# A change to a kernel

A Trainium2 kernel in Tile for eight cores. Each change is traced through the code before it is run; then its result is given, and at the end why.

## The inputs

From the reference program:

~~~python
kernel_name = 'mk_adaln_d1_jaxref_r8_02c83b'
~~~

The reference program's inputs, by name, type and shape, before any split over the cores:

~~~text
L0_attn_x: bfloat16 [2, 512, 512]
L0_attn_wq: bfloat16 [512, 4096]
L0_attn_wk: bfloat16 [512, 1024]
L0_attn_wv: bfloat16 [512, 1024]
L0_attn_wo: bfloat16 [4096, 512]
L0_ffn_w12: bfloat16 [1024, 512]
L0_ffn_b12: bfloat16 [1024]
L0_ffn_w3: bfloat16 [512, 512]
L0_ffn_b3: bfloat16 [512]
L0_c: bfloat16 [2, 512]
L0_wmod: bfloat16 [512, 3072]
~~~

## The kernel

This version passes the check below.

~~~python
from contextlib import ExitStack
import numpy as np
import ml_dtypes
import concourse.bass as bass
import concourse.tile as tile
from concourse import mybir
from concourse.libnrt import (
    CoreAddress,
    get_dma_mask_from_physical,
    logical_to_physical_core_id,
)
BF = mybir.dt.bfloat16
F32 = mybir.dt.float32
ACT = mybir.ActivationFunctionType
OP = mybir.AluOpType
AX = mybir.AxisListType
ENG = mybir.EngineType
GROUP = ("core_b", "hbm")
ORDER = """
K0@0 K1@1 rawK0 gb m2K0 Q0@2 m1K0 rawK1 m2K1 Q3@0 m1K1 rawQ0 g1Q0 m2Q0 Q1@1 rawQ3 m2Q3 da0 Q2@2 m1Q3 rawQ1 db0 m2Q1
da2 Q7@0 m1Q1 rawQ2 db2 m2Q2 Q6@1 m1Q2 rawQ7 da1 m2Q7 S020@0 db1 Q4@2 rawQ6 tt020 g1Q7 m2Q6 ex020 m1Q6 S013@1 S023@2
S033@0 tt013 rawQ4 da4 Q5@0 tt023 ex013 db4 tt033 ex023 g1Q4 S032@1 m2Q4 S030@2 rawQ5 tt032 V3@1 ex033 g1Q5 S031@0
m2Q5 S012@1 tt030 V0@2 ve3 ex032 tt031 da3 S132@2 ex030 V2@0 rp032 db3 tt132 S022@0 ex031 pn032 tt012 S133@2 tt022
S021@1 pn033 ve0 ex132 rp030 tt021 S010@0 V1@1 pn030 tt010 ex022 tt133 pn031 S110@1 S130@0 ve2 rp022 ex021 tt110
S131@2 go Xtr pn022 T030@0 tt130 ve1 ex133 pn023 S121@1 rp020 tt131 S111@0 T031@1 pn020 ex130 tt111 S011@2 M@2 pn021
rp132 te030 ex131 pn132 te031 ex111 S112@0 T020@0 pn133 rp130 tt011 ex010 T021@1 tt112 pn131 W03@0 ex110 tt121 Ma
pn130 te021 ex012 rp110 te020 S113@2 S100@0 ex011 pn110 T131@1 rp012 pn111 tt113 oe03 T130@0 rp010 te131 pn013 Mag
S120@1 ex112 pn012 S123@2 te130 W02@1 ex113 pn010 tt123 pn011 ex121 W13@0 rp112 tt100 pn112 tt120 ex123 pn113 rc121 Mb
S101@2 oe02 S122@0 Msg S103@1 pn121 T010@1 Mm oe13 T110@0 tt101 ex120 Mtr tt103 tt122 S001@2 S102@1 O3@2 ex103 rc123
rc120 te010 pn123 ex122 tt001 pn120 ex100 rc103 rc122 te110 ex101 pn122 ex001 rc100 rc101 tt102 S000@0 pn103 S002@2
T120@1 tt000 ex102 pn100 rc001 tt002 W11@1 pn101 ex000 rc102 te120 pn001 ex002 S003@1 T121@0 pn102 oe11 W01@0 tt003
rc002 te121 ex003 pn002 T100@1 rc000 W12@1 oe01 pn000 rc003 te100 pn003 W10@0 oe12 T000@0 O1@0 oe10 te000 pm3 snd3 G1
W00@1 G4 O2@0 oe00 G3 G0 G2 pm1 O0a@2 pm2 snd1 snd2 O0b@1 pm0 snd0 pm0b snd0b
"""
SWAP_BY_DMA = ('K0', 'K1', 'Q0', 'Q1', 'Q2', 'Q3', 'Q4', 'Q5', 'Q6', 'Q7')
NT = 512
HD = 128
def input_shard_spec():
    return {
        "L0_attn_x": ("core_a", None, None),
        "L0_attn_wq": (None, GROUP),
        "L0_attn_wk": (None, GROUP),
        "L0_attn_wv": (None, GROUP),
        "L0_attn_wo": (GROUP, None),
        "L0_c": ("core_a", None),
        "L0_ffn_w12": (("core_a", "core_b", "hbm"), None),
        "L0_ffn_w3": (("core_a", "core_b", "hbm"), None),
    }
def _rope_tables():
    theta, factor, hi_ff, lo_ff, orig = 500000.0, 8.0, 4.0, 1.0, 1024
    inv = 1.0 / theta ** (np.arange(0, HD, 2, dtype=np.float64) / HD)
    wavelen = 2.0 * np.pi / inv
    low_wl, high_wl = orig / lo_ff, orig / hi_ff
    smooth = (orig / wavelen - lo_ff) / (hi_ff - lo_ff)
    scaled = np.where(wavelen > low_wl, inv / factor, inv)
    mid = (wavelen <= low_wl) & (wavelen >= high_wl)
    scaled = np.where(mid, (1 - smooth) * inv / factor + smooth * inv, scaled).astype(np.float32)
    freqs = np.arange(NT, dtype=np.float32)[:, None] * scaled[None, :]
    cos, sin = np.cos(freqs).T, np.sin(freqs).T
    cos_t = np.concatenate([cos, cos], axis=0)
    sin_t = np.concatenate([sin, -sin], axis=0)
    return cos_t.astype(ml_dtypes.bfloat16), sin_t.astype(ml_dtypes.bfloat16)
def kernel(tc, ins, outs):
    nc = tc.nc
    x_d = ins["L0_attn_x"]
    wq_d, wk_d, wv_d, wo_d = (ins["L0_attn_w" + n] for n in "qkvo")
    w12_d, b12_d, w3_d, b3_d = (ins["L0_ffn_" + n] for n in ("w12", "b12", "w3", "b3"))
    c_d, wmod_d = ins["L0_c"], ins["L0_wmod"]
    out_d = outs[0]
    pid = nc.sync.partition_id()
    cos_np, sin_np = _rope_tables()
    eye = np.eye(128, dtype=ml_dtypes.bfloat16)
    tri = np.where(np.tril(np.ones((128, 128), dtype=bool)), 0.0, -1e30).astype(ml_dtypes.bfloat16)
    ca_np = np.concatenate([eye, np.roll(eye, 64, axis=1)], axis=1)
    cb_np = np.concatenate([cos_np, sin_np, tri], axis=1)
    ca_d = nc.inline_tensor(ca_np, name="consts_a")
    cb_d = nc.inline_tensor(cb_np, name="consts_b")
    with ExitStack() as st:
        cp = st.enter_context(tc.sbuf_pool(name="const", bufs=1))
        wp = st.enter_context(tc.sbuf_pool(name="work", bufs=3))
        psum = st.enter_context(tc.psum_pool(name="psum", bufs=1))
        early = ExitStack()
        ep = early.enter_context(tc.sbuf_pool(name="prologue", bufs=1))
        early.enter_context(tc.manual_schedule(engines={ENG.PE, ENG.SP, ENG.DVE, ENG.Activation, ENG.Pool}))
        def bank(kind, slot, name):
            if kind == "t":
                return psum.tile([128, 1024], BF, name=name, tag=f"t{slot}")
            return psum.tile([128, 512], F32, name=name, tag=f"{kind}{slot}")
        wz = cp.tile([128, 512], BF, name="wz")
        nc.vector.memset(wz[:], 0.0)
        def warm(n, slot):
            t = bank("s", slot, "warm")
            for _ in range(n):
                nc.tensor.matmul(t[:], lhsT=wz[:, 0:128], rhs=wz[:], start=True, stop=True)
        c_sb = cp.tile([128, 4], BF, name="c_sb")
        nc.gpsimd.dma_start(out=c_sb[:], in_=c_d[0].rearrange("(p k) -> p k", k=4))
        x_sb = ep.tile([128, 4, 512], BF, name="x_sb")
        for t, q in ((0, nc.sync), (1, nc.scalar), (2, nc.sync), (3, nc.sync)):
            q.dma_start(out=x_sb[:, t, :], in_=x_d[0][t * 128 : (t + 1) * 128, :])
        consts_a = cp.tile([128, 256], BF, name="consts_a")
        nc.scalar.dma_start(out=consts_a[:], in_=ca_d[:, :])
        ident, perm = consts_a[:, 0:128], consts_a[:, 128:256]
        wmod = ep.tile([128, 4, 1024], BF, name="wmod")
        wmod_v = wmod_d.rearrange("(p k) n -> p k n", k=4)
        for j, q in ((0, nc.sync), (1, nc.scalar)):
            q.dma_start(out=wmod[:, :, j * 512 : (j + 1) * 512], in_=wmod_v[:, :, j * 512 : (j + 1) * 512])
        w12_sb = ep.tile([128, 512], BF, name="w12_sb")
        nc.sync.dma_start(out=w12_sb[:], in_=w12_d[:, :])
        w3_sb = ep.tile([64, 512], BF, name="w3_sb")
        nc.sync.dma_start(out=w3_sb[:], in_=w3_d[:, :])
        wk = cp.tile([128, 4, 256], BF, name="wk")
        nc.sync.dma_start(out=wk[:], in_=wk_d.rearrange("(k p) n -> p k n", p=128))
        cs = cp.tile([128, 1024], BF, name="cs")
        nc.sync.dma_start(out=cs[:], in_=cb_d[:, 0:1024])
        cos_t, sin_t = cs[:, 0:512], cs[:, 512:1024]
        wq = [cp.tile([128, 4, 512], BF, name=f"wq{j}") for j in range(2)]
        wq_v = wq_d.rearrange("(k p) n -> p k n", p=128)
        nc.sync.dma_start(out=wq[0][:], in_=wq_v[:, :, 0:512])
        mask = cp.tile([128, 512], BF, name="mask")
        nc.gpsimd.memset(mask[:, 0:384], 0.0)
        nc.sync.dma_start(out=mask[:, 384:512], in_=cb_d[:, 1024:1152])
        wv = cp.tile([128, 4, 256], BF, name="wv")
        nc.sync.dma_start(out=wv[:], in_=wv_d.rearrange("(k p) n -> p k n", p=128))
        nc.sync.dma_start(out=wq[1][:], in_=wq_v[:, :, 512:1024])
        blk = pid % 4
        wmb = cp.tile([128, 4, 4, 128], BF, name="wmb")
        wo = cp.tile([128, 8, 512], BF, name="wo")
        b12 = cp.tile([128, 1024], BF, name="b12")
        nc.gpsimd.memset(b12[:], 0.0)
        b3 = cp.tile([128, 512], BF, name="b3")
        xm = cp.tile([128, 512], BF, name="xm")
        def load_gate_weights():
            nc.gpsimd.memset(wmb[0:1, 0, 0, 0:1], 0.0)
            for j, sec in enumerate((2, 5, 3, 4)):
                nc.sync.dma_start(out=wmb[:, :, j, :], in_=wmod_v[:, :, bass.ds(blk * 128 + sec * 512, 128)])
        def load_output_weights():
            nc.gpsimd.memset(wo[0:1, 0, 0:1], 0.0)
            nc.sync.dma_start(out=wo[:], in_=wo_d.rearrange("(h p) n -> p h n", p=128))
            nc.sync.dma_start(out=b12[0:1, :], in_=b12_d[:].unsqueeze(0))
            nc.sync.dma_start(out=b3[:], in_=b3_d[:].unsqueeze(0).broadcast_to([128, 512]))
            nc.sync.dma_start(out=xm[:], in_=x_d[0][bass.ds(blk * 128, 128), :])
        halves = cp.tile([128, 4], F32, name="halves")
        nc.gpsimd.memset(halves[:], -0.5)
        ones = cp.tile([128, 128], BF, name="ones")
        nc.gpsimd.memset(ones[:], 1.0)
        mean = cp.tile([128, 128], BF, name="mean")
        nc.gpsimd.memset(mean[:], 1.0 / 128)
        gath = [cp.tile([128, 2, 3, 256], BF, name=f"gath{p}") for p in range(2)]
        gath4 = cp.tile([128, 512], BF, name="gath4")
        stats = cp.tile([128, 4, 6], F32, name="stats")
        mv = cp.tile([128, 4, 2], F32, name="mv")
        rstd = cp.tile([128, 4], F32, name="rstd")
        xh = ep.tile([128, 4, 512], BF, name="xh")
        th = cp.tile([128, 4], F32, name="th")
        ch = cp.tile([128, 4], F32, name="ch")
        sc = cp.tile([128, 4], BF, name="sc")
        scb = cp.tile([128, 4, 128], BF, name="scb")
        mod1 = cp.tile([128, 8], F32, name="mod1")
        def rstd_pair(t0, between):
            for t in (t0, t0 + 1):
                nc.vector.bn_aggr(mv[:, t, :], stats[:, t, :])
            between()
            nc.vector.tensor_scalar(rstd[:, t0 : t0 + 2], mv[:, t0 : t0 + 2, 1], 1e-5, None, OP.add)
            nc.gpsimd.tensor_tensor(rstd[:, t0 : t0 + 2], rstd[:, t0 : t0 + 2], halves[:, 0:2], OP.pow)
        def normalize(t):
            nc.vector.tensor_scalar(xh[:, t, :], x_sb[:, t, :], mv[:, t, 0:1], rstd[:, t : t + 1], OP.subtract, OP.mult)
        mod_ps = {}
        def mod_cols(slot, base):
            t = mod_ps[slot] = bank("mm", slot // 4, "mod_ps")
            for j in range(4):
                for k in range(4):
                    nc.tensor.matmul(
                        t[:, j : j + 1],
                        lhsT=wmod[:, k, base + j * 128 : base + (j + 1) * 128],
                        rhs=sc[:, k : k + 1],
                        start=(k == 0),
                        stop=(k == 3),
                    )
        pts = [bank("t", j, "hT_ps") for j in range(2)]
        def transpose_x(t):
            for k in range(4):
                nc.tensor.transpose(
                    pts[k // 2][:, (k % 2) * 512 + t * 128 : (k % 2) * 512 + (t + 1) * 128], xh[:, t, k * 128 : (k + 1) * 128], ident
                )
        warm(14, 0)
        nc.vector.bn_stats(stats[:, 0, :], x_sb[:, 0, :])
        nc.vector.bn_stats(stats[:, 1, :], x_sb[:, 1, :])
        nc.vector.bn_stats(stats[:, 2, :], x_sb[:, 2, :])
        nc.scalar.activation(out=th[:], in_=c_sb[:], func=ACT.Tanh, scale=0.5)
        rstd_pair(0, lambda: nc.vector.tensor_scalar(ch[:], c_sb[:], 0.5, None, OP.mult))
        nc.vector.bn_stats(stats[:, 3, :], x_sb[:, 3, :])
        rstd_pair(2, lambda: nc.vector.scalar_tensor_tensor(sc[:], th[:], 1.0, ch[:], OP.add, OP.mult))
        nc.scalar.activation(out=scb[:], in_=sc[:].unsqueeze(2).broadcast_to([128, 4, 128]), func=ACT.Copy)
        for t in range(4):
            normalize(t)
        transpose_x(0)
        mod_cols(4, 512)
        for t in (1, 2, 3):
            transpose_x(t)
        mod_cols(0, 0)
        nc.vector.tensor_scalar(mod1[:, 4:8], mod_ps[4][:, 0:4], 1.0, None, OP.add)
        nc.vector.tensor_copy(out=mod1[:, 0:4], in_=mod_ps[0][:, 0:4])
        hT = [cp.tile([128, 512], BF, name=f"hT{k}") for k in range(4)]
        for k in range(4):
            src = pts[k // 2][:, (k % 2) * 512 : (k % 2 + 1) * 512]
            if k < 2:
                nc.vector.tensor_scalar(hT[k][:], src, mod1[:, 4 + k : 5 + k], mod1[:, k : k + 1], OP.mult, OP.add)
            else:
                nc.scalar.activation(out=hT[k][:], in_=src, func=ACT.Identity, scale=mod1[:, 4 + k : 5 + k], bias=mod1[:, k : k + 1])
        mine_w = cp.tile([128, 768], BF, name="mine_w")
        wt_bank = bank("mm", 2, "wT_ps")[:].bitcast(BF)
        wt_ps = [wt_bank[:, 0:512], wt_bank[:, 512:1024]]
        for k in range(4):
            nc.tensor.transpose(wt_ps[0][:, k * 128 : (k + 1) * 128], w12_sb[:, k * 128 : (k + 1) * 128], ident)
        for k in range(4):
            nc.tensor.transpose(wt_ps[1][:, k * 64 : (k + 1) * 64], w3_sb[:, k * 128 : (k + 1) * 128], ident[0:64, 0:64])
        nc.vector.tensor_copy(out=mine_w[:, 0:512], in_=wt_ps[0])
        nc.vector.tensor_scalar(mine_w[:, 512:768], wt_ps[1][:, 0:256], 0.5, None, OP.mult)
        early.close()
        lp = st.enter_context(tc.sbuf_pool(name="late", bufs=1))
        st.enter_context(tc.manual_schedule(engines={ENG.PE, ENG.SP, ENG.DVE, ENG.Activation, ENG.Pool}))
        pairs = (("K0", "Q0"), ("Q1", "Q2"), ("K1", "Q3"), ("Q4", "Q5"), ("Q6", "Q7"))
        qk = cp.tile([128, 10, 512], BF, name="qk")
        slot_of = {h: 2 * g + j for g, pair in enumerate(pairs) for j, h in enumerate(pair)}
        qT = [qk[:, slot_of[f"Q{h}"], :] for h in range(8)]
        kT = [qk[:, slot_of[f"K{h}"], :] for h in range(2)]
        v_sb = [cp.tile([128, 256], BF, name=f"v{t}") for t in range(4)]
        op = {}
        live = {}
        def define(name):
            def wrap(fn):
                op[name] = fn
                return fn
            return wrap
        m2_pair = {}
        def swap_add(g, a, b):
            nc.gpsimd.dma_start(out=qk[a : a + 64, 2 * g : 2 * g + 2, :], in_=m2_pair[g][b : b + 64, :, :], accum_op=OP.add)
        for g in range(5):
            op[f"da{g}"] = lambda g=g: swap_add(g, 0, 64)
            op[f"db{g}"] = lambda g=g: swap_add(g, 64, 0)
        def head(h, dst, w, col, scale):
            @define(h)
            def _(slot):
                acc = live["acc" + h] = bank("mm", slot, "qk_ps")
                for k in (0, 2, 1, 3):
                    nc.tensor.matmul(acc[:], lhsT=w[:, k, col : col + 128], rhs=hT[k][:], start=(k == 0), stop=(k == 3))
            @define("raw" + h)
            def _():
                raw = live["raw" + h] = wp.tile([128, 512], BF, name="raw", tag="raw", bufs=4)
                nc.scalar.activation(out=raw[:], in_=live["acc" + h][:], func=ACT.Copy, scale=scale)
            def times_cos(eng):
                m1 = dst
                if h not in SWAP_BY_DMA:
                    m1 = live["m1" + h] = wp.tile([128, 512], BF, name="m1", tag="m1", bufs=4)
                eng.tensor_tensor(m1[:], live["raw" + h][:], cos_t, OP.mult)
            op["m1" + h] = lambda: times_cos(nc.vector)
            op["g1" + h] = lambda: times_cos(nc.gpsimd)
            @define("m2" + h)
            def _():
                g, j = divmod(slot_of[h], 2)
                if g not in m2_pair:
                    m2_pair[g] = wp.tile([128, 2, 512], BF, name="m2", tag="m2", bufs=3)
                live["m2" + h] = m2_pair[g][:, j, :]
                nc.vector.tensor_mul(live["m2" + h], live["raw" + h][:], sin_t)
            @define("F" + h)
            def _(slot):
                r = live["r" + h] = bank("mm", slot, "rope_ps")
                nc.tensor.matmul(r[:], lhsT=ident, rhs=live["m1" + h][:], start=True, stop=False)
                nc.tensor.matmul(r[:], lhsT=perm, rhs=live["m2" + h], start=False, stop=True)
            @define("re" + h)
            def _():
                nc.scalar.activation(out=dst[:], in_=live["r" + h][:], func=ACT.Copy)
        for kv in range(2):
            head(f"K{kv}", kT[kv], wk, kv * 128, HD ** -0.5)
        for h in range(8):
            head(f"Q{h}", qT[h], wq[h // 4], (h % 4) * 128, 1.0)
        def v_block(t):
            @define(f"V{t}")
            def _(slot):
                acc = live[f"V{t}"] = bank("mm", slot, "v_ps")
                for k in range(4):
                    nc.tensor.matmul(
                        acc[:, 0:256], lhsT=hT[k][:, t * 128 : (t + 1) * 128], rhs=wv[:, k, :], start=(k == 0), stop=(k == 3)
                    )
            @define(f"ve{t}")
            def _():
                nc.scalar.activation(out=v_sb[t][:], in_=live[f"V{t}"][:, 0:256], func=ACT.Copy)
        for t in range(4):
            v_block(t)
        oT = {}
        def scores(kv, i, hh):
            n = (i + 1) * 128
            key = f"{kv}{i}{hh}"
            pair, col = f"{kv}{i}{hh // 2}", slice(hh % 2, hh % 2 + 1)
            @define("S" + key)
            def _(slot):
                s = live["s" + key] = bank("s", slot, "s_ps")
                nc.tensor.matmul(s[:, 0:n], lhsT=qT[kv * 4 + hh][:, i * 128 : n], rhs=kT[kv][:, 0:n], start=True, stop=True)
            @define("tt" + key)
            def _():
                sm = live["sm" + key] = wp.tile([128, n], F32, name="sm", tag=f"sm{i}", bufs=(8, 6, 4, 3)[i])
                nm = live["nm" + key] = wp.tile([128, 1], F32, name="nm", tag="nm", bufs=32)
                nc.vector.tensor_tensor_reduce(
                    out=sm[:],
                    in0=live["s" + key][:, 0:n],
                    in1=mask[:, 512 - n : 512],
                    scale=-1.0,
                    scalar=3e38,
                    op0=OP.add,
                    op1=OP.min,
                    accum_out=nm[:],
                )
            @define("ex" + key)
            def _():
                p = live["p" + key] = wp.tile([128, n], BF, name="p", tag=f"p{i}", bufs=8)
                if "ssum" + pair not in live:
                    live["ssum" + pair] = wp.tile([128, 2], F32, name="ssum", tag="ssum", bufs=16)
                nc.scalar.activation(
                    out=p[:], in_=live["sm" + key][:], func=ACT.Exp, bias=live["nm" + key][:], scale=-1.0, accum_out=live["ssum" + pair][:, col]
                )
            def recip(cols):
                if "rs" + pair not in live:
                    live["rs" + pair] = wp.tile([128, 2], F32, name="rs", tag="rs", bufs=16)
                nc.vector.reciprocal(live["rs" + pair][:, cols], live["ssum" + pair][:, cols])
            op["rc" + key] = lambda: recip(col)
            op["rp" + key] = lambda: recip(slice(0, 2))
            @define("pn" + key)
            def _():
                q = live["pn" + key] = wp.tile([128, n], BF, name="pn", tag=f"pn{i}", bufs=8)
                nc.gpsimd.tensor_scalar(q[:], live["p" + key][:], live["rs" + pair][:, col], 1.0, OP.mult, OP.mult)
        def turn(kv, i, g):
            key = f"{kv}{i}{g}"
            m = min(2, i + 1 - 2 * g)
            @define("T" + key)
            def _(slot):
                pt = live["pt" + key] = bank("t", slot, "pT_ps")
                for j in range(m):
                    c0 = (2 * g + j) * 128
                    for hh in range(4):
                        nc.tensor.transpose(
                            pt[:, j * 512 + hh * 128 : j * 512 + (hh + 1) * 128], live[f"pn{kv}{i}{hh}"][:, c0 : c0 + 128], ident
                        )
            def evacuate(on_act):
                pT = live["pT" + key] = wp.tile([128, m * 512], BF, name="pT", tag=f"pT{m}", bufs=4)
                if on_act:
                    nc.scalar.activation(out=pT[:], in_=live["pt" + key][:, 0 : m * 512], func=ACT.Copy)
                else:
                    nc.vector.tensor_copy(out=pT[:], in_=live["pt" + key][:, 0 : m * 512])
            op["te" + key] = lambda: evacuate(False)
            op["ta" + key] = lambda: evacuate(True)
        def weigh(kv, i):
            @define(f"W{kv}{i}")
            def _(slot):
                acc = live[f"o{kv}{i}"] = bank("mm", slot, "o_ps")
                for j in range(i + 1):
                    pT = live[f"pT{kv}{i}{j // 2}"]
                    off = (j % 2) * 512
                    nc.tensor.matmul(
                        acc[:], lhsT=v_sb[j][:, kv * 128 : (kv + 1) * 128], rhs=pT[:, off : off + 512], start=(j == 0), stop=(j == i)
                    )
            @define(f"oe{kv}{i}")
            def _():
                o = oT[kv, i] = wq[kv][:, i, :]
                nc.scalar.activation(out=o, in_=live[f"o{kv}{i}"][:], func=ACT.Copy)
        for kv in range(2):
            for i in range(4):
                for hh in range(4):
                    scores(kv, i, hh)
                for g in range((i + 2) // 2):
                    turn(kv, i, g)
                weigh(kv, i)
        recv = [cp.tile([128, 4, 256], BF, name=f"recv{h}") for h in range(2)]
        wT = cp.tile([128, 8, 768], BF, name="wT")
        gall = cp.tile([128, 8, 512], BF, name="gall")
        cc = st.enter_context(
            tc.collective(replica_groups=[list(range(8))], shared_outs=[recv[0][:], recv[1][:], *(g[:] for g in gath), gath4[:], wT[:], gall[:]], sems=9)
        )
        sem_w, sem_m, sem_r0, sem_r1, *sems_y = cc.sems
        @define("Xtr")
        def _():
            cc.remote_dma_broadcast_einops(wT[:], mine_w[:], remote_sem=sem_w, repeat="R p f -> S p R f")
            cc.wait_inc(sem_w, 16, acquire=[wT[:]])
        gm = lp.tile([128, 4, 512], BF, name="gm")
        mine_g = cp.tile([128, 512], BF, name="mine_g")
        sgn = cp.tile([128, 256], F32, name="sgn")
        mag = cp.tile([128, 256], F32, name="mag")
        @define("M")
        def _(slot):
            g_ps = live["M"] = bank("mm", slot, "g_ps")
            for k in range(4):
                nc.tensor.matmul(g_ps[:], lhsT=scb[:, k, :], rhs=wmb[:, k, :, :], start=(k == 0), stop=(k == 3))
        op["gb"] = load_gate_weights
        op["go"] = load_output_weights
        op["Msg"] = lambda: nc.vector.tensor_scalar(sgn[:], live["M"][:, 0:256], 0.0, 0.5, OP.is_ge, OP.subtract)
        op["Ma"] = lambda: nc.scalar.activation(out=mine_g[:, 256:384], in_=live["M"][:, 256:384], func=ACT.Copy)
        op["Mb"] = lambda: nc.vector.tensor_scalar(mine_g[:, 384:512], live["M"][:, 384:512], 1.0, None, OP.add)
        op["Mag"] = lambda: nc.scalar.activation(out=mag[:], in_=live["M"][:, 0:256], func=ACT.Abs, scale=2.0)
        op["Mm"] = lambda: nc.vector.scalar_tensor_tensor(mine_g[:, 0:256], mag[:], 0.5, sgn[:], OP.max, OP.mult)
        @define("Mtr")
        def _():
            cc.remote_dma_broadcast_einops(gall[:], mine_g[:], remote_sem=sem_m, repeat="R p f -> S p R f")
            cc.wait_inc(sem_m, 16, acquire=[gall[:]])
            nc.sync.dma_start(out=gm[:], in_=gall[:].rearrange("p (b r) n -> p b r n", b=2)[:, bass.ds(pid // 4, 1), :, :])
        def send(arm, to, out_ap, in_ap, sem):
            me = arm.logical % 8
            phys = logical_to_physical_core_id(arm.logical - me + to, arm.node_id_4)
            dst = CoreAddress.from_physical(phys)
            cc.remote_dma(
                out_ap,
                in_ap,
                remote_sem=sem,
                pid=dst.pnc,
                routing_id=dst.rid,
                dma_engine_mask=get_dma_mask_from_physical(arm.pa.phys, phys),
            )
        def project_out(i, name, c0, w, kind):
            part = live[f"part{i}"]
            @define("O" + name)
            def _(slot):
                acc = live["O" + name] = bank(kind, slot, "pj_ps")
                for kv in range(2):
                    for h in range(4):
                        nc.tensor.matmul(
                            acc[:, 0:w],
                            lhsT=oT[kv, i][:, h * 128 : (h + 1) * 128],
                            rhs=wo[:, kv * 4 + h, c0 : c0 + w],
                            start=(kv == 0 and h == 0),
                            stop=(kv == 1 and h == 3),
                        )
        def gate_and_send(i, name, src, c0, w):
            part = live[f"part{i}"]
            @define("pm" + name)
            def _():
                nc.vector.tensor_mul(
                    part[:, c0 : c0 + w].rearrange("p (s n) -> p s n", n=128),
                    live["O" + src][:, 0:w].rearrange("p (s n) -> p s n", n=128),
                    gm[:, c0 // 128 : (c0 + w) // 128, 0:128],
                )
            @define("snd" + name)
            def _():
                for arm in tc.SwitchCoreId([ENG.Pool], n=128):
                    me = arm.logical % 8
                    for p in range(c0 // 256, (c0 + w) // 256):
                        send(arm, (me & 4) | i, recv[p][:, me % 4, :], part[:, p * 256 : (p + 1) * 256], (sem_r0, sem_r1)[p])
        for i in range(4):
            live[f"part{i}"] = lp.tile([128, 512], BF, name=f"part{i}")
        for i in range(1, 4):
            project_out(i, str(i), 0, 512, "mm" if i > 1 else "s")
            gate_and_send(i, str(i), str(i), 0, 512)
        project_out(0, "0a", 0, 256, "s")
        project_out(0, "0b", 256, 256, "s")
        gate_and_send(0, "0", "0a", 0, 256)
        gate_and_send(0, "0b", "0b", 256, 256)
        V = nc.vector
        gb3 = lp.tile([128, 512], F32, name="gb3")
        w3g = lp.tile([128, 4, 8, 64], BF, name="w3g")
        gb = gm[:, :, 128:256]
        def fold_gate(m):
            nc.vector.tensor_tensor(
                w3g[:, m, :, :].rearrange("p (s r) n -> p s r n", s=4),
                wT[:, :, 512 + m * 64 : 512 + (m + 1) * 64].rearrange("p (s r) n -> p s r n", s=4),
                gb.rearrange("p s (r n) -> p s r n", r=2),
                OP.mult,
            )
        op["G0"] = lambda: V.tensor_tensor(gb3[:].rearrange("p (s n) -> p s n", s=4), gb, b3[:].rearrange("p (s n) -> p s n", s=4), OP.mult)
        for m in range(4):
            op[f"G{m + 1}"] = lambda m=m: fold_gate(m)
        for tok in ORDER.split():
            name, _, slots = tok.partition("@")
            op[name](*slots)
        x1 = [bank("mm", q, "rs_ps") for q in (2, 1)]
        uv = [bank("mm", 0, "f_ps")]
        filler = bank("s", 0, "filler")
        uv += [bank("s", q, "f_ps") for q in (2, 1)]
        pt = [bank("t", q, "h2_ps")[:].bitcast(F32) for q in range(2)]
        uv.append(filler)
        def bias(q):
            for m in range(2):
                r = q * 2 + m
                nc.tensor.matmul(uv[q][:, m * 128 : (m + 1) * 128], lhsT=b12[:, r * 128 : (r + 1) * 128], rhs=ones[:], start=(m == 0), stop=False)
        for p in range(2):
            nc.tensor.matmul(x1[p][:, 0:256], lhsT=ident, rhs=xm[:, p * 256 : (p + 1) * 256], start=True, stop=False)
        for p in range(2):
            cc.wait_inc((sem_r0, sem_r1)[p], 64, acquire=[recv[p][:]])
            for s in range(4):
                nc.tensor.matmul(x1[p][:, 0:256], lhsT=ident, rhs=recv[p][:, s, :], start=False, stop=(s == 3))
        for q in range(4):
            bias(q)
        for p in range(2):
            for j in range(2):
                nc.tensor.matmul(
                    pt[p][:, j * 128 : (j + 1) * 128], lhsT=gm[:, 2 * p + j, 256:384], rhs=mean[:], start=(j == 0), stop=False
                )
        for _ in range(10):
            nc.tensor.matmul(uv[3][:, 0:256], lhsT=wz[:, 0:128], rhs=wz[:, 0:256], start=False, stop=False)
        stats2 = lp.tile([128, 2, 6], F32, name="stats2")
        mv2 = cp.tile([128, 2], F32, name="mv2")
        rstd2 = cp.tile([128, 1], F32, name="rstd2")
        for p in range(2):
            nc.vector.bn_stats(stats2[:, p, :], x1[p][:, 0:256])
        nc.vector.bn_aggr(mv2[:], stats2[:])
        nc.vector.tensor_scalar(rstd2[:], mv2[:, 1:2], 1e-5, None, OP.add)
        nc.gpsimd.tensor_tensor(rstd2[:], rstd2[:], halves[:, 0:1], OP.pow)
        xc = [lp.tile([128, 256], F32, name=f"xc{p}") for p in range(2)]
        for p in range(2):
            nc.vector.scalar_tensor_tensor(
                xc[p][:].rearrange("p (s n) -> p s n", n=128),
                x1[p][:, 0:256].rearrange("p (s n) -> p s n", n=128),
                mv2[:, 0:1],
                gm[:, 2 * p : 2 * p + 2, 384:512],
                OP.subtract,
                OP.mult,
            )
        xh2 = [lp.tile([128, 256], BF, name=f"xh2_{p}") for p in range(2)]
        h2T = [lp.tile([128, 256], BF, name=f"h2T{p}") for p in range(2)]
        nc.vector.tensor_scalar(xh2[0][:], xc[0][:], rstd2[:], None, OP.mult)
        nc.vector.tensor_scalar(xh2[1][:], xc[1][:], rstd2[:], None, OP.mult)
        for p in range(2):
            for j in range(2):
                nc.tensor.matmul(
                    pt[p][:, j * 128 : (j + 1) * 128], lhsT=xh2[p][:, j * 128 : (j + 1) * 128], rhs=ident, start=False, stop=(j == 1)
                )
        nc.vector.tensor_copy(out=h2T[0][:], in_=pt[0][:, 0:256])
        nc.scalar.activation(out=h2T[1][:], in_=pt[1][:, 0:256], func=ACT.Copy)
        xb = [lp.tile([128, 256], F32, name=f"xb{p}") for p in range(2)]
        for p in range(2):
            nc.vector.tensor_add(xb[p][:], gb3[:, p * 256 : (p + 1) * 256], x1[p][:, 0:256])
        for q in range(4):
            for m in range(2):
                for k in range(4):
                    nc.tensor.matmul(
                        uv[q][:, m * 128 : (m + 1) * 128],
                        lhsT=wT[:, q * 2 + m, k * 128 : (k + 1) * 128],
                        rhs=h2T[k // 2][:, (k % 2) * 128 : (k % 2 + 1) * 128],
                        start=False,
                        stop=(m == 1 and k == 3),
                    )
        tg = [lp.tile([128, 256], F32, name=f"tg{q}") for q in range(2)]
        sg = [lp.tile([128, 256], F32, name=f"sglu{q}") for q in range(2)]
        x4 = [lp.tile([128, 256], BF, name=f"x4_{q}") for q in range(2)]
        for q in range(2):
            nc.scalar.activation(out=tg[q][:], in_=uv[q][:, 0:256], func=ACT.Tanh, scale=0.5)
            nc.vector.scalar_tensor_tensor(sg[q][:], tg[q][:], 1.0, uv[q][:, 0:256], OP.add, OP.mult)
        for q in range(2):
            nc.vector.tensor_mul(x4[q][:], sg[q][:], uv[2 + q][:, 0:256])
        y = lp.tile([128, 512], BF, name="y")
        y_ps = [bank("mm", q, "y_ps") for q in (2, 1)]
        for p in range(2):
            for m in range(4):
                nc.tensor.matmul(
                    y_ps[p][:, 0:256],
                    lhsT=x4[m // 2][:, (m % 2) * 128 : (m % 2 + 1) * 128],
                    rhs=w3g[:, m, p * 4 : (p + 1) * 4, :],
                    start=(m == 0),
                    stop=(m == 3),
                )
            nc.vector.tensor_add(y[:, p * 256 : (p + 1) * 256], y_ps[p][:, 0:256], xb[p][:])
        def half(p):
            return y[:, p * 256 : (p + 1) * 256]
        for p in range(2):
            for arm in tc.SwitchCoreId([ENG.Pool], n=128):
                me = arm.logical % 8
                if me in (1, 2, 3):
                    send(arm, 0, gath[p][:, 0, me - 1, :], half(p), sems_y[p])
                elif me > 4 and p == 1:
                    for h in range(2):
                        send(arm, 0, gath[h][:, 1, me - 5, :], half(h), sems_y[2 + h])
                elif me == 4 and p == 1:
                    send(arm, 0, gath4[:], y[:], sems_y[4])
                elif me == 0:
                    cc.wait_inc(sems_y[p], 3 * 16, acquire=[gath[p][:, 0, :, :]])
                    if p == 1:
                        for h in range(2):
                            cc.wait_inc(sems_y[2 + h], 3 * 8, acquire=[gath[h][:, 1, :, :]])
                        cc.wait_inc(sems_y[4], 8, acquire=[gath4[:]])
        out_v = out_d.rearrange("b (s p) d -> p b s d", p=128)
        def store(p, b):
            nc.sync.dma_start(out=out_v[:, b, 1:4, p * 256 : (p + 1) * 256], in_=gath[p][:, b, :, :])
        with tc.If(pid == 0):
            store(0, 0)
            store(0, 1)
            nc.sync.dma_start(out=out_v[:, 0, 0, :], in_=y[:])
            store(1, 0)
            store(1, 1)
            nc.sync.dma_start(out=out_v[:, 1, 0, :], in_=gath4[:])
~~~

## The check

Each version is built for the chip and then run in the instruction-level simulator with its race detector on. The run must end, and the outputs must be finite and agree with the reference within bounds. A version can fail by a data race, a semaphore race, a deadlock, NaN or inf, wrong values, a read of memory that it has not written, or a refusal by the build. The simulator fills memory that was never written with NaN and refuses most reads of bytes that still belong to an earlier tile. Tile gives a tile its slot at its first write; tiles of one tag take their slots in the order in which the code first writes them, while other ready work may be reordered; a deadlock over slots is found when the kernel is built.

## Change 1, to the kernel above

~~~diff
--- before.py
+++ after.py
@@ -373,9 +373,10 @@
         wT = cp.tile([128, 8, 768], BF, name="wT")
         gall = cp.tile([128, 8, 512], BF, name="gall")
         cc = st.enter_context(
-            tc.collective(replica_groups=[list(range(8))], shared_outs=[recv[0][:], recv[1][:], *(g[:] for g in gath), gath4[:], wT[:], gall[:]], sems=9)
+            tc.collective(replica_groups=[list(range(8))], shared_outs=[recv[0][:], recv[1][:], *(g[:] for g in gath), gath4[:], wT[:], gall[:]], sems=10)
         )
-        sem_w, sem_m, sem_r0, sem_r1, *sems_y = cc.sems
+        sem_w, sem_m, sem_r0, sem_r1, sem_sent, *sems_y = cc.sems
+        sent = [0] * 128
         @define("Xtr")
         def _():
             cc.remote_dma_broadcast_einops(wT[:], mine_w[:], remote_sem=sem_w, repeat="R p f -> S p R f")
@@ -405,13 +406,16 @@
             me = arm.logical % 8
             phys = logical_to_physical_core_id(arm.logical - me + to, arm.node_id_4)
             dst = CoreAddress.from_physical(phys)
+            mask = get_dma_mask_from_physical(arm.pa.phys, phys)
+            sent[arm.logical] += bin(mask).count("1")
             cc.remote_dma(
                 out_ap,
                 in_ap,
                 remote_sem=sem,
                 pid=dst.pnc,
                 routing_id=dst.rid,
-                dma_engine_mask=get_dma_mask_from_physical(arm.pa.phys, phys),
+                dma_engine_mask=mask,
+                local_sem=sem_sent,
             )
         def project_out(i, name, c0, w, kind):
             part = live[f"part{i}"]
@@ -573,6 +577,9 @@
                         for h in range(2):
                             cc.wait_inc(sems_y[2 + h], 3 * 8, acquire=[gath[h][:, 1, :, :]])
                         cc.wait_inc(sems_y[4], 8, acquire=[gath4[:]])
+                if p == 1:
+                    sources = [live[f"part{i}"][:] for i in range(4)] + [y[:]]
+                    cc.wait_inc(sem_sent, sent[arm.logical], acquire_for_writing=sources, block_collective=True)
         out_v = out_d.rearrange("b (s p) d -> p b s d", p=128)
         def store(p, b):
             nc.sync.dma_start(out=out_v[:, b, 1:4, p * 256 : (p + 1) * 256], in_=gath[p][:, b, :, :])
~~~

### Trace

1. The hunks, in the diff's order.
 - Hunk 1: `sems=9` becomes `sems=10`. The unpack gains `sem_sent` ahead of `*sems_y`, and a host-side list `sent = [0] * 128` is added.
 - Hunk 2: `send` binds `mask`, adds its bit count to `sent[arm.logical]`, and passes `local_sem=sem_sent`. Every `remote_dma` out of `part0..3` and `y` is touched.
 - Hunk 3: in the final `SwitchCoreId` arms, at `p == 1`, a wait on `sem_sent` for `sent[arm.logical]` is added, with `acquire_for_writing` over four parts and `y`, and `block_collective=True`.
 - No tile, tag, PSUM bank or shape changes.

2. Semaphore unpacking. Could an index shift leave `sems_y` short? Before, 9 minus 4 names gave five. Now `sem_w, sem_m, sem_r0, sem_r1, sem_sent` take five of ten, and five remain. The uses are `sems_y[p]` (0, 1), `sems_y[2 + h]` (2, 3) and `sems_y[4]`. All exist and none coincides with `sem_sent`. One more semaphore is needed out of the 256 on the core, of which some are reserved. Closed.

3. Name scope. `sent` and `sem_sent` are bound before `send` is defined, and `send` is first called from `op[name](*slots)` in the ORDER loop, later still. `sent[arm.logical] += ...` mutates a list element, so no `nonlocal` is needed. `SwitchCoreId(..., n=128)` gives logical numbers 0 to 127, so the list length fits. `bin(mask)` needs an integer-like mask; the name `dma_engine_mask` agrees with that, but the helper's body is left out.

4. Which sends are traced before the final wait reads the count? ORDER contains `snd3`, `snd1`, `snd2`, `snd0` and `snd0b`, each once.
 - `snd1..3` have c0=0 and w=512, so `range(0, 2)` gives two sends each.
 - `snd0` has `range(0, 1)` and `snd0b` has `range(1, 2)`, one send each.
 - Each arm therefore issues 3*2+1+1 = 8 sends of parts. Every destination is `(me & 4) | i`, in the same group of four, the core itself included for one i.

5. Increments per send, against constants in the passing code. `cc.wait_inc((sem_r0, sem_r1)[p], 64, ...)` covers four senders of the same four, so 16 each, self included. The waits for y use `3 * 16` from cores 1 to 3, `3 * 8` from cores 5 to 7, and 8 from core 4. A send within four thus signals 16 and one across signals 8, the pattern of one increment per engine in the mask. The Trainium skill's DMA page says that each participating engine's last descriptor posts a +1 to the semaphore. If the local increment follows the same engines, the bit count is the right unit. How `local_sem` is raised inside `remote_dma` is left out.

6. Totals by arm.
 - me = 0: 8*16 = 128, and no y send.
 - me = 1, 2, 3: 128, then 16 at p=0 and 16 at p=1, which is 160.
 - me = 4: 128 + 8 = 136.
 - me = 5, 6, 7: at p=1 two sends of 8, which is 144.
 The wait stands after the `if/elif` chain inside the arm body, at `p == 1`. Python evaluates `sent[arm.logical]` after that arm's last `send`, and the p=0 loop over all 128 arms has finished by then. No later `send` exists. Does an arm add to another arm's count? The index is `arm.logical`, so no. Each runtime core takes one arm per switch, and the same logical number in all of them, so the traced sum equals what it issues.

7. Could the wait be met by the wrong increments? The DMA page warns that two DMAs in flight sharing a semaphore can satisfy an intermediate threshold with a mixture of completions. Here up to ten DMAs share `sem_sent`, but the only wait asks for the entire sum. No proper subset reaches it, so meeting it requires every completion. No second wait or clear on this semaphore is printed, and `sem_sent` is never passed as a `remote_sem`, so no peer adds to it. The semaphore race closes on the full total.

8. Deadlock. The added wait follows all sends on Pool's order. For me = 0 it also follows the waits on `sems_y`. Those depend on cores 1 to 7 issuing their y sends, which precede the added waits in those cores' own arms. At p=0 no new wait exists, so cores 5 to 7 reach p=1. A core's local completions need only its own DMAs to finish, and no destination has to execute anything to let a write land. There is no cycle among cores. Core 0's Pool waits for arrivals first and its own 128 second; those sends were issued long before.

9. Operands of `acquire_for_writing`. `live[f"part{i}"]` is assigned for i in 0..3 as `lp.tile([128, 512], BF, ...)`. Do other keys overwrite them? Softmax keys are of the form `"p" + key` with digits, `"pt..."`, `"pT..."` and `"pn..."`; none is `part0`. Every part is written: `pm1..3` cover 512 columns, and `pm0` with `pm0b` cover 0:256 and 256:512. `y` is written in both halves by `tensor_add`. All five tiles live in `lp`, still open, since it is entered on `st`.

10. Is `y` used afterwards? Yes: `nc.sync.dma_start(out=out_v[:, 0, 0, :], in_=y[:])` under `tc.If(pid == 0)`. An acquisition for writing orders later accesses behind the wait; nothing printed replaces the bytes. The store therefore runs on SP after Pool's wait, reading the value from the `tensor_add` instructions. The stores of `gath` already follow Pool's waits in the same arms. Could SP be needed by Pool in return? All SP loads and `gm` precede the y sends, and the stores come last, so no loop forms. Parts have no later access at all.

11. Neighbours and legality. The added instruction is a semaphore wait on Pool, which the switch already includes through `[ENG.Pool]`; waits on `sems_y` run in that place already. It touches no PSUM. `local_sem`, `acquire_for_writing` and `block_collective` are keyword arguments of functions whose bodies are not printed; the Trainium skill does not say how they are handled. No printed line contradicts them.

12. Weighing. The riskiest new access is the `sem_sent` wait with a per-arm count. It closes on `sent[arm.logical] += bin(mask).count("1")`, giving 128, 160, 136 or 144, the full sum of what the arm issued, consistent with the 16 and 8 of the arrival waits. The second risk, the read of `y` after its acquisition, keeps its data and is ordered. What remains open is only the unseen handling of the keywords. The forecast is that the version passes with unchanged values and a slightly later end.

Verdict before the run: it passes the check (chance of passing: 77 in 100).

### Result

The version passed the check.

## Why change 1 passed

A near version deadlocked:

~~~text
concourse.bass_interp.DeadlockException: Deadlock detected!
 Core 7 deadlocked waiting for Sem105 (collective_4_88), sem=144 is_ge 2560 in instruction I-7018
 Core 7 deadlocked waiting for Sem97 (barrier_Pool_Activation_PE_DVE_SP_release), sem=0 is_ge 1 in instruction I-4962
~~~

From that version to this one:

~~~diff
--- before.py
+++ after.py
@@ -377,5 +377,5 @@
         )
         sem_w, sem_m, sem_r0, sem_r1, sem_sent, *sems_y = cc.sems
-        sent = [0] * 8
+        sent = [0] * 128
         @define("Xtr")
         def _():
@@ -408,5 +408,5 @@
             dst = CoreAddress.from_physical(phys)
             mask = get_dma_mask_from_physical(arm.pa.phys, phys)
-            sent[me] += bin(mask).count("1")
+            sent[arm.logical] += bin(mask).count("1")
             cc.remote_dma(
                 out_ap,
@@ -580,5 +580,5 @@
                 if p == 1:
                     sources = [live[f"part{i}"][:] for i in range(4)] + [y[:]]
-                    cc.wait_inc(sem_sent, sent[me], acquire_for_writing=sources, block_collective=True)
+                    cc.wait_inc(sem_sent, sent[arm.logical], acquire_for_writing=sources, block_collective=True)
         out_v = out_d.rearrange("b (s p) d -> p b s d", p=128)
         def store(p, b):
~~~

The easiest place to break is the count in the added wait. `SwitchCoreId([ENG.Pool], n=128)` makes the Python body run for all 128 arms, but a core executes only one arm per switch. `sent[arm.logical] += bin(mask).count("1")` keeps one sum for each arm, so `sent[arm.logical]` is what that core's own sends raise: 128 for me = 0, 160 for 1 to 3, 136 for 4, 144 for 5 to 7.

The near version used `sent[me]`, with `me = arm.logical % 8`, so 16 arms added to one entry. Its message shows core 7 with `sem=144`, exactly 128 + 16, against 2560, which is 16 * 160. The figure 2560 is the largest total announced over the arms, reached by me = 1 to 3. A settled fact explains why core 7 can meet it: a wait after the join takes the largest count over the arms. An arm with me = 7 announces at most 16 * 144 = 2304, so the 2560 in I-7018 belongs to a wait after the join. With the present index the largest is 160, and the join pads the smaller arms up to it.

The rule that decides comes from the code and the message: a wait on a semaphore that only the core's own sends raise may ask for no more than those sends, with the join's padding, bring. The pass says nothing about the chip.

The trace in hindsight. Step 6 decided it: totals per arm, evaluated after each arm's last `send`.
Step 7, "the only wait asks for the entire sum": every announced count is also waited for at the kernel's end, there up to 160.
Step 8, "Core 0's Pool waits for arrivals first": the `sems_y` declarations execute nothing on Pool by default.
Step 10, "The store therefore runs on SP after Pool's wait": `acquire_for_writing` holds later writes only, and the store reads `y`; it needs only the `tensor_add` results. Step 12 repeats this where it calls that read ordered.
Step 10, "The stores of `gath` already follow Pool's waits": no Pool wait stands there; the stores themselves wait for the counts, through `acquire=`.
Step 11, "waits on `sems_y` run in that place already": the same error; only the new wait, by `block_collective=True`, runs on Pool.
Steps 3, 5 and 11 rested on left-out helper bodies. The pass settles that the keywords are accepted; `sem=144` supports the bit count as the local increment.

To carry over. When a count is summed at trace time inside `SwitchCoreId` arms, check that its index separates every arm, and compare the wait with what one core issues.
